# A change to a kernel

A Trainium2 kernel in raw Bass. Each change is traced through the code before it is run; then its result is given, and at the end why.

## The inputs

The reference program's inputs, by name, type and shape:

~~~text
x: float32 [32, 128, 256]
ctx_1024: float32 [32, 128, 256]
mask_BxS2_ik0: int32 [32, 128]
g_xattn: float32 [2]
g_ffn: float32 [2]
L0_xattn_W_Q: float32 [256, 256]
L0_xattn_b_Q: float32 [256]
L0_xattn_W_K: float32 [256, 256]
L0_xattn_b_K: float32 [256]
L0_xattn_W_V: float32 [256, 256]
L0_xattn_b_V: float32 [256]
L0_xattn_W_O: float32 [256, 256]
L0_xattn_b_O: float32 [256]
L0_ffn_router_w: float32 [256, 8]
L0_ffn_router_b: float32 [8]
L0_ffn_W1: float32 [8, 256, 1024]
L0_ffn_b1: float32 [8, 1024]
L0_ffn_W2: float32 [8, 1024, 256]
L0_ffn_b2: float32 [8, 256]
L1_xattn_Wq: float32 [256, 256]
L1_xattn_Wk: float32 [256, 256]
L1_xattn_Wv: float32 [256, 256]
L1_ffn_router_w: float32 [8, 256]
L1_ffn_w_gate: float32 [8, 512, 256]
L1_ffn_w_up: float32 [8, 512, 256]
L1_ffn_w_down: float32 [8, 256, 512]
~~~

## The kernel

This version passes the check below. Parts that the changes do not touch are left out, as marked.

~~~python
from contextlib import ExitStack
import numpy as np
import concourse.bass as bass
from concourse import mybir
F32 = mybir.dt.float32
F32R = mybir.dt.float32r
I32 = mybir.dt.int32
U32 = mybir.dt.uint32
ACT = mybir.ActivationFunctionType
ALU = mybir.AluOpType
AX = mybir.AxisListType
B, S, D, NH, DK = 32, 128, 256, 16, 16
T = B * S
E = 8
F0, F1 = 1024, 512
G = 4
NG = B // G
TS = 256
REG = T + TS
NT = (2 * T - E) // TS + E
ROW = D + 2
ROWS = (D + 1, D + 2)
W0N = 2 * F0 + 8 * D + 8
W1N = 2 * 2 * F1 + 4 * D
EPS = 1e-5
JIT = 0.02
MAGIC = 0x5F3759DF
# ... lines 28 to 34 stand in the diff
C_REG = C_IOTA + 32
C_LT = C_REG + 32
C_TILE = C_LT + 64
C_TOK = C_TILE + NT - E
C_PAD = C_TOK + 2 * B
NC_ = C_PAD + ROW
def constants():
    c = np.zeros((128, NC_), np.float32)
    p = np.arange(128)
    c[:, C_ID:C_ID + 128] = np.eye(128)
    c[:, C_UT:C_UT + 128] = p[:, None] < p[None, :]
    c[:, C_ONE:C_ONE + 128] = 1.0
    c[:, C_CAUS:C_CAUS + 128] = np.where(p[None, :] > p[:, None], NEG_R, 0.0)
    c[:, C_IOTA:C_IOTA + 32] = np.tile(np.arange(E), G)
    c[:, C_REG:C_REG + 32] = np.tile(np.arange(E) * REG, G)
    c[:, C_LT:C_LT + 64] = (np.arange(E)[None, :] <= np.arange(E)[:, None]).reshape(-1)
    c[:, C_TILE:C_TILE + NT - E] = np.arange(NT - E)
# ... lines 52 to 56 left out
class Mark:
    def __init__(self, sem, keys, step=1):
        self.sem, self.step, self.n = sem, step, 0
        self.keys = [k if isinstance(k, tuple) else (k,) for k in keys]
        self.value = {k: (i + 1) * step for i, k in enumerate(self.keys)}
# ... lines 62 to 67 left out
class Chain:
    def __init__(self, sem):
        self.sem, self.n = sem, 0
    def up(self):
        self.n += 1
        return self.sem, 1
    @property
    def now(self):
        return self.sem, self.n
class Once:
    def __init__(self, eng):
        self.eng, self.been = eng, {}
    def wait_ge(self, sem, n):
        if n > self.been.get(sem.name, 0):
            self.eng.wait_ge(sem, n)
            self.been[sem.name] = n
class Part:
# ... lines 85 to 91 stand in the diff
        (self.max, self.index, self.sel, self.gates, self.exp, self.gates2, self.rk, self.rank, self.rows, self.scatter) = (
# ... lines 93 to 99 stand in the diff
    return g if m == 0 and 0 < g < NG else None
def bat(s, k):
    b, m = divmod(s - k, 4)
    return b if m == 0 and 0 <= b < B else None
def program(nc, A):
    ctx = ExitStack()
    with ctx:
        def sb(name, shape, dt=F32):
            return ctx.enter_context(nc.sbuf_tensor(name, shape, dt))
        def mark(name, keys, step=1):
            return Mark(ctx.enter_context(nc.semaphore(name)), keys, step)
        def chain(name):
            return Chain(ctx.enter_context(nc.semaphore(name)))
        xs_d = [nc.dram_tensor(n, (E * REG, m), F32, kind="Internal").ap() for n, m in zip(("xs_scr", "xs1_scr"), ROWS)]
        ys_d = [nc.dram_tensor("ys_scr", (2 * T, D), F32, kind="Internal").ap(), A["out"].rearrange("b s d -> (b s) d")]
        cst = sb("cst", [128, NC_])
# ... lines 116 to 122 stand in the diff
        U2 = sb("U2", [128, W0N + 8])
        U3 = sb("U3", [128, 4096])
        XR = sb("XR", [128, 2, G, ROW])
        OT = sb("OT", [128, 2, 2, 2, 128], F32R)
        U4 = sb("U4", [128, 4 * ROW + 4 * D + 4])
        MK = sb("MK", [128, 2, G, 128], F32R)
        IR = sb("IR", [128, 128], F32R)
        rw = sb("rw", [128, 2, 2, E])
        rb = sb("rb", [128, E])
        bqk = sb("bqk", [128, 3, 2])
        bo = sb("bo", [128, D])
        gt = sb("gt", [128, 4])
        th = sb("th", [128, 4])
        xi = sb("xi", [128, 4, 2], I32)
        xg = sb("xg", [128, 4, 2])
        su = sb("su", [128, NT - E])
        b1s = sb("b1s", [128, 2, 8])
# ... lines 140 to 144 left out
        rec = sb("rec", [128, 2, NH])
# ... lines 146 to 170 left out
        WH = KXR[:, 0:4096]
# ... lines 172 to 178 left out
        KT = U1[:, 0:4096].bitcast(F32R).rearrange("p (r b z m k) -> p r b z m k", r=2, b=G, z=2, m=2)
# ... lines 180 to 184 left out
        PT = U3[:, 1536:3072].rearrange("p (r h k) -> p r h k", r=3, h=4)
# ... lines 186 to 192 left out
        PS = [ctx.enter_context(nc.psum_tensor(f"ps{i}", [128, 512], F32)) for i in range(8)]
        SB_, PTB, OB, BK, BO_, HBK, YB, XB = PS[0:3], PS[3:5], PS[5], PS[6], PS[7], PS[0:4], PS[4:6], PS[6:8]
        ident = cst[:, C_ID:C_ID + 128]
        oview = A["out"].rearrange("b s d -> s b d")
        xin = A["x"].rearrange("b s d -> s b d")
        def xr(g):
            return XR if g < NG - 1 else XR2
        LL = range(2)
        units = [(L, i) for L in LL for i in range(NU)]
        bats = [(L, b) for L in LL for b in range(B)]
        gt2 = [(L, g, t) for L in LL for g in range(NG) for t in range(2)]
        grps = [(L, g) for L in LL for g in range(NG)]
# ... lines 205 to 212 left out
        d_x = [mark(f"d_x{g}", [g], 16) for g in range(NG)]
        d_ctx = [mark(f"d_ctx{r}", [k for k in grps if k[1] % 2 == r], 16) for r in range(2)]
        d_mi = mark("d_mi", range(NG), 16)
        d_k = [mark(f"d_k{r}", [(L, b, h) for L, b in bats if b % 2 == r for h in range(8)], 16) for r in range(2)]
        d_yl = [mark(f"d_yl{r}", [b for b in range(B) if b % 3 == r], 16) for r in range(3)]
        d_out = mark("d_out", range(NG), 16)
        d_sc = [mark(f"d_sc{r}", [(L,) + p.key + (z, j) for L in LL for p in PARTS if p.g % 2 == r for z in range(2) for j in range(p.lo, p.hi)], 16) for r in range(2)]
        d_fw = [mark(f"d_fw{n}", tiles, 16) for n in range(4)]
        d_b1 = [mark(f"d_b1{r}", [i for i in range(NT) if i % 2 == r], 16) for r in range(2)]
        d_fx = [mark(f"d_fx{r}", [k for k in tiles if k[1] % 2 == r], 16) for r in range(2)]
        d_b2 = [mark(f"d_b2{r}", [i for i in range(NT) if i % 2 == r], 16) for r in range(2)]
        d_fy = [mark(f"d_fy{r}", [k for k in tile2 if k[1] % 2 == r], 16) for r in range(2)]
        d_pad = [mark(f"d_pad{x}", LL, 16) for x in range(E)]
        d_w2 = mark("d_w2", range(3), 16)
        s_th, s_bq, s_ir, s_va = (mark(n, [0]) for n in ("s_th", "s_bq", "s_ir", "s_va"))
        s_kz = mark("s_kz", [(L, r) for L in LL for r in range(2)])
        s_wq = mark("s_wq", LL)
        WORDER = ((1, 0, 2, 3), (1, 0, 2))
        s_wh = mark("s_wh", [(L, i) for L in LL for i in WORDER[L]])
        s_wl = mark("s_wl", [(L, i) for L in LL for i in WORDER[L]])
# ... lines 233 to 238 stand in the diff
        a_xt, v_xt, a_q, v_q, a_k, v_k, a_v = (mark(n, gt2) for n in ("a_xt", "v_xt", "a_q", "v_q", "a_k", "v_k", "a_v"))
        a_ct, v_st1 = (mark(n, grps) for n in ("a_ct", "v_st1"))
        p_ct, v_ct = mark("p_ct", [k for k in grps if k != (1, 0)]), mark("v_ct", [(1, 0)])
        v_ln1 = mark("v_ln1", grps)
        p_rs1 = mark("p_rs1", [k for k in grps if k != (1, 0)])
        p_rs2 = mark("p_rs2", [k for k in prts if k[1] < NG - 1])
        p_mf, v_mk = mark("p_mf", range(NG)), mark("v_mk", range(NG))
        v_on, v_xup = mark("v_on", bats), mark("v_xup", bats)
        p_xb, a_ot, v_ot = (mark(n, range(B)) for n in ("p_xb", "a_ot", "v_ot"))
        v_yl = mark("v_yl", range(B))
        v_rs2, a_xr, p_tok, v_lg, v_sel, v_ga1, a_gx, v_ga, v_rk, v_pi = (
            mark(n, prts) for n in ("v_rs2", "a_xr", "p_tok", "v_lg", "v_sel", "v_ga1", "a_gx", "v_ga", "v_rk", "v_pi"))
        v_xr = mark("v_xr", prts)
        a_lt = mark("a_lt", prt2)
        v_pd, v_tl = mark("v_pd", LL), mark("v_tl", LL)
        m_x, a_x, v_x, v_xi = (mark(n, tiles) for n in ("m_x", "a_x", "v_x", "v_xi"))
        m_h, a_h, a_hh, v_h = mark("m_h", hid), mark("a_h", hid), mark("a_hh", hid), mark("v_h", hid)
# ... lines 256 to 262 left out
        v_c, p_c = chain("v_c"), chain("p_c")
# ... lines 264 to 274 left out
        def uses_bk(L):
            out = []
            for s in range(FIRST, LAST):
                for name, at, empty in (("xt", X0, v_xt), ("q", Q0, v_q), ("k", K0, v_k), ("v", V0, a_v)):
                    for n in range(2):
                        if (g := grp(s, at[n])) is not None:
                            out.append(((name, g, n), empty[L, g, n]))
                for p in PARTS:
                    for t in range(2):
                        if s == p.lt[t]:
                            out.append((("lt", p.key, t), a_lt[(L,) + p.key + (t,)]))
                    if s == p.e1:
                        out.append((("lg", p.key), v_lg[(L,) + p.key]))
                    if s == p.rk:
                        out.append((("rk", p.key), v_rk[(L,) + p.key]))
            return out
        before, place = {}, {}
        for L in LL:
            uses, nb = uses_bk(L), L + 1
            for (_, empty), (use, _) in zip(uses, uses[nb:]):
                before[(L,) + use] = empty
            for n, (use, _) in enumerate(uses):
                place[(L,) + use] = (BK, BO_)[n % nb]
            for n in range(2):
# ... lines 299 to 304 stand in the diff
        def ct_low(L, g):
            return (v_ct if (L, g) == (1, 0) else p_ct)[L, g]
        def banks_out(w, L):
            w.wait_ge(*a_p[L, NU - 1])
            w.wait_ge(*a_pt[L, NU - 1])
            w.wait_ge(*v_on[L, B - 1])
            w.wait_ge(*a_v[L, NG - 1, 1])
            w.wait_ge(*v_rk[(L,) + PARTS[-1].key])
            w.wait_ge(*v_lg[(L,) + PARTS[-1].key])
            if L == 0:
                w.wait_ge(*v_xup[0, B - 1])
        def experts_out(w, L):
            w.wait_ge(*m_dn[L, NT - 1, 1])
            w.wait_ge(*m_y[L][L, NT - 1, 1])
            w.wait_ge(*v_h[L, NT - 1, 3])
            w.wait_ge(*p_w3[L, NT - 1])
            w.wait_ge(*d_fy[(NT - 1) % 2][L, NT - 1, 1])
# ... lines 322 to 327 left out
        def pe_proj(e, L, bank, wi, src, m):
            ms = slice(m * 128, m * 128 + 128)
            for t in range(2):
                ins = three(e, bank[:, :], (WR[:, wi, 0, t, ms], WR[:, wi, 1, t, ms]), (src[:, 0, t], src[:, 1, t]), t == 0, t == 1)
            return ins
        def pe_turn(e, w, L, g, t):
            w.wait_ge(*v_ln1[L, g])
            w.wait_ge(*d_cst[0])
            bank = place[L, "xt", g, t]
            for j in range(G):
                ins = e.transpose(bank[:, j * 128:(j + 1) * 128], XN[:, j, t * 128:(t + 1) * 128], ident)
            ins.then_inc(*m_xt(L, g, t))
        def pe_query(e, w, L, g, m):
            w.wait_ge(*s_wl[L, 0])
            w.wait_ge(*v_xt[L, g, 1])
            pe_proj(e, L, place[L, "q", g, m], 0, XT, m).then_inc(*m_q(L, g, m))
        def pe_key(e, w, L, g, m):
            w.wait_ge(*s_wl[L, 1])
            w.wait_ge(*ct_low(L, g))
            pe_proj(e, L, place[L, "k", g, m], 1, CT, m).then_inc(*m_k(L, g, m))
        def pe_value(e, w, L, g, h):
            w.wait_ge(*s_wl[L, 2])
            for j in range(2):
                bs = slice((2 * h + j) * 128, (2 * h + j + 1) * 128)
                for t in range(2):
                    ins = three(e, place[L, "v", g, h][:, j * 256:(j + 1) * 256], (CT[:, 0, t, bs], CT[:, 1, t, bs]),
                                (WR[:, 2, 0, t], WR[:, 2, 1, t]), t == 0, t == 1)
            ins.then_inc(*m_v(L, g, h))
        def pe_first(e, w, L):
            if L == 0:
                w.wait_ge(*s_kz[0, 0])
                for n in range(WARM):
                    e.matmul(PTB[1][:, :], KXR[:, 0:128], KXR[:, 0:512], start=True, stop=True)
            for m in range(2):
                pe_key(e, w, L, 0, m)
            for h in range(2):
                pe_value(e, w, L, 0, h)
            for t in range(2):
                pe_turn(e, w, L, 0, t)
            for m in range(2):
                w.wait_ge(*v_k[L, 0, m])
                pe_query(e, w, L, 0, m)
        def pe_attention(e, w, L):
# ... lines 371 to 380 stand in the diff
                if 0 <= s + 4 < NU:
                    i = s + 4
                    b, m, z = i // 4, (i // 2) % 2, i % 2
                    g, j, bank = b // G, b % G, SB_[i % 3]
                    w.wait_ge(*v_q[L, g, 1])
                    if i < 2:
                        w.wait_ge(*a_v[L, 0, i])
                    w.wait_ge(*d_k[b % 2][L, b, 7])
                    if i >= 3:
                        w.wait_ge(*a_p[L, i - 3])
                    js = slice(j * 128, j * 128 + 128)
                    kh, kl = (KX[:, b % 2, p, m, 4 * z:4 * z + 4, :].rearrange("p h k -> p (h k)") for p in range(2))
                    ins = three(e, bank[:, :], (QR[:, g % 2, 0, m, js], QR[:, g % 2, 1, m, js]), (kh, kl), True, L == 0)
                    if L == 1:
                        w.wait_ge(*v_mk[g])
# ... lines 396 to 401 stand in the diff
                            bank_free(w, L, name, g, n)
                            project(e, w, L, g, n)
                if L == 0 and s == 1:
                    w.wait_ge(*s_bo[0])
# ... lines 406 to 418 stand in the diff
                        ins = three(e, BO_[:, 0:D], (OT[:, b % 2, 0, t, :], OT[:, b % 2, 1, t, :]), (WR[:, 3, 0, t], WR[:, 3, 1, t]), t == 0, t == 1)
                    ins.then_inc(*m_op(b))
                for p in PARTS:
                    k = (L,) + p.key
                    for t in range(2):
                        if s == p.lt[t]:
                            w.wait_ge(*v_xr[k])
                            bank_free(w, L, "lt", p.key, t)
                            for j in range(p.lo, p.hi):
                                ins = e.transpose(place[L, "lt", p.key, t][:, j * 128:(j + 1) * 128], xr(p.g)[:, 0, j, t * 128:(t + 1) * 128], ident)
                            ins.then_inc(*m_lt(*k, t))
                    if s == p.e1:
                        w.wait_ge(*a_lt[k + (1,)])
                        w.wait_ge(*d_small[4])
                        bank_free(w, L, "lg", p.key)
                        for j in range(p.lo, p.hi):
                            for t in range(2):
                                ins = e.matmul(place[L, "lg", p.key][:, j * E:(j + 1) * E], LT[:, t, j * 128:(j + 1) * 128], rw[:, L, t, :], start=t == 0, stop=t == 1)
                        ins.then_inc(*m_lg(*k))
                    if s == p.rk:
                        w.wait_ge(*v_sel[k])
                        bank_free(w, L, "rk", p.key)
                        sv = SEL[:, p.js].rearrange("p g e -> p (g e)")
                        e.matmul(place[L, "rk", p.key][:, 0:p.n * E], cst[:, C_UT:C_UT + 128], sv, start=True, stop=True)
                        e.matmul(place[L, "rk", p.key][:, 32:32 + p.n * E], cst[:, C_ONE:C_ONE + 128], sv, start=True, stop=True).then_inc(*m_rk(*k))
                if 0 <= s - 2 < NU:
                    i = s - 2
                    b, m, z = i // 4, (i // 2) % 2, i % 2
                    g, j = b // G, b % G
                    v = (2 * g + j // 2) % 3
# ... lines 449 to 459 stand in the diff
            w.wait_ge(*d_fx[i % 2][L, i])
            if i >= 2:
                w.wait_ge(*v_x[L, i - 2])
            for t in range(2):
                for a in range(2):
                    ins = e.transpose(bank[:, t * 256 + a * 128:t * 256 + (a + 1) * 128], xt[:, i % 2, a, t * 128:(t + 1) * 128], ident)
            ins.then_inc(*m_x(L, i))
        def pe_up(e, w, L, i):
            w.wait_ge(*v_x[L, i])
            for q in range(4):
                w.wait_ge(*l_w[q // 2][L, i])
                if i:
                    w.wait_ge(*(v_h[1, i - 1, q] if L else a_h[0, i - 1, q]))
                for z in range(2):
                    f = q if L else 2 * q + z
                    for t in range(2):
                        c = t * (F0, F1)[L] + f * 128 + z * L * 2 * F1
# ... lines 477 to 503 left out
        def act_weight(e, w, L, i):
# ... lines 505 to 507 left out
            e.activation(WR[:, i, 0], WS[:, i], ACT.Copy).then_inc(*s_wh(L, i))
        def act_context(e, w, L, g):
# ... lines 510 to 512 left out
            e.activation(CT[:, 0], CX[:, g % 2], ACT.Copy).then_inc(*a_ct(L, g))
        def act_turn(e, w, L, g, t):
# ... lines 515 to 517 left out
            e.activation(XT[:, 0, t], place[L, "xt", g, t][:, :], ACT.Copy).then_inc(*a_xt(L, g, t))
        def act_query(e, w, L, g, m):
# ... lines 520 to 522 left out
            bank = place[L, "q", g, m]
            if L == 0:
                w.wait_ge(*s_bq[0])
                ins = e.activation(QR[:, g % 2, 0, m], bank[:, :], ACT.Identity, bias=bqk[:, 0, m:m + 1])
            else:
                ins = e.activation(QR[:, g % 2, 0, m], bank[:, :], ACT.Copy)
            ins.then_inc(*a_q(L, g, m))
        def act_key(e, w, L, g, m):
            w.wait_ge(*m_k[L, g, m])
            bank4 = place[L, "k", g, m][:, :].rearrange("p (b k) -> p b k", b=G)
            if g >= 2 and m == 0:
                for b in range((g - 1) * G - 2, (g - 1) * G):
                    w.wait_ge(*d_k[b % 2][L, b, 7])
            if L == 0:
                w.wait_ge(*s_bq[0])
                ins = e.activation(KT[:, g % 2, :, 0, m], bank4, ACT.Identity, bias=bqk[:, 1, m:m + 1])
            else:
                ins = e.activation(KT[:, g % 2, :, 0, m], bank4, ACT.Copy)
            ins.then_inc(*a_k(L, g, m))
        def act_value(e, w, L, g, h):
            n = 2 * g + h
            w.wait_ge(*m_v[L, g, h])
# ... lines 545 to 551 stand in the diff
                act_context(e, w, 0, 0)
                act_weight(e, w, 0, 0)
                act_weight(e, w, 0, 2)
            else:
                w.wait_ge(*m_dn[0, NT - 1, 1])
                act_context(e, w, 1, 0)
            for m in range(2):
                act_key(e, w, L, 0, m)
            for h in range(2):
                act_value(e, w, L, 0, h)
            for n in range(2):
                act_turn(e, w, L, 0, n)
            for m in range(2):
                act_query(e, w, L, 0, m)
            if L == 0:
                act_weight(e, w, 0, 3)
                w.wait_ge(*d_small[4])
                e.activation(th[:, :], gt[:, :], ACT.Tanh).then_inc(*s_th(0))
# ... lines 570 to 575 stand in the diff
                    if i >= 3:
                        w.wait_ge(*m_t[L, i - 3])
                    for h in range(4):
                        ins = e.activation(PB[:, i % 3, h], SB_[i % 3][:, h * 128:(h + 1) * 128], ACT.Exp, bias=mx[:, i % 4, h:h + 1], scale=-1.0)
                    ins.then_inc(*a_p(L, i))
                if 0 <= s < NU:
                    i = s
                    w.wait_ge(*m_t[L, i])
                    if i >= 3:
                        w.wait_ge(*m_av[L, i - 3])
                    e.activation(PT[:, i % 3].rearrange("p h k -> p (h k)"), PTB[i % 2][:, :], ACT.Copy).then_inc(*a_pt(L, i))
                if (g := grp(s, -2)) is not None:
                    act_context(e, w, L, g)
                for at, take in ((X0, act_turn), (Q0, act_query), (K0, act_key), (V0, act_value)):
# ... lines 590 to 596 stand in the diff
                    e.activation(OT[:, b % 2, 0].rearrange("p t n -> p (t n)"), BO_[:, 0:256], ACT.Copy).then_inc(*a_ot(b))
                for p in PARTS:
                    k, g, js = (L,) + p.key, p.g, p.js
                    for t in range(2):
                        if s == p.lt[t]:
                            cs = slice(p.lo * 128, p.hi * 128)
                            w.wait_ge(*m_lt[k + (t,)])
                            if p.lo == 0 and g:
                                w.wait_ge(*m_lg[L, g - 1, 0])
                            e.activation(LT[:, t, cs], place[L, "lt", p.key, t][:, cs], ACT.Copy).then_inc(*a_lt(*k, t))
                    if s == p.lt[1]:
                        w.wait_ge(*v_xr[k])
                        if p.lo == 0 and 0 < g < NG - 1:
                            w.wait_ge(*d_sc[(g - 1) % 2][L, g - 1, 0, 1, G - 1])
                        e.activation(xr(g)[:, 1, js, 0:D], xr(g)[:, 0, js, 0:D], ACT.Copy).then_inc(*a_xr(*k))
                    if s == p.exp:
                        if L == 0:
# ... lines 614 to 619 left out
        def pad(e, w, L, x):
            w.wait_ge(*v_pd[L])
            v = e.value_load(pdi[0:1, x:x + 1], min_val=0, max_val=E * REG - TS)
            e.dma_start(xs_d[L][bass.ds(v, TS), :].rearrange("(a p) d -> p a d", a=2),
                        cst[:, C_PAD:C_PAD + ROWS[L]][:, None, :].to_broadcast([128, 2, ROWS[L]])).then_inc(*d_pad[x](L))
        def act_w(e, w, L, i, n):
# ... lines 626 to 628 left out
            e.activation(w_cols(L, WH, n), w_raw(L, n), ACT.Copy).then_inc(*a_w[n](L, i))
        def act_turn_x(e, w, L, i):
# ... lines 631 to 633 left out
            e.activation(XS[i % 2][:, 0], XB[i % 2][:, :], ACT.Copy).then_inc(*a_x(L, i))
        def act_y(e, w, i):
# ... lines 636 to 639 left out
            for a in range(2):
                e.activation(yo[:, i % 2, a], YB[a][:, 0:D], ACT.Copy, scale=xg[:, i % 4, a:a + 1]).then_inc(*a_y(1, i, a))
# ... lines 642 to 654 left out
        def act_hidden_high(e, w, L, i, q):
# ... lines 656 to 659 left out
            if L == 0:
                ins = e.activation(HS[r][:, 0, 2 * q:2 * q + 2], HB[:, r, 2 * q:2 * q + 2], ACT.Copy)
            else:
                ins = e.activation(HS[r][:, 0, q], HBK[q][:, 256:512], ACT.Copy)
            ins.then_inc(*a_hh(L, i, q))
        def act_experts(e, w, L):
            for x in range(1, 4):
                pad(e, w, L, x)
            w.wait_ge(*m_s[L, NU - 1])
            act_w(e, w, L, 0, 0)
            act_w(e, w, L, 0, 1)
            w.wait_ge(*m_t[L, NU - 1])
            w.wait_ge(*m_av[L, NU - 1])
# ... lines 673 to 726 left out
        def dve_turn(e, w, L, g, t):
            w.wait_ge(*a_xt[L, g, t])
            e.tensor_tensor(XT[:, 1, t], place[L, "xt", g, t][:, :], XT[:, 0, t].bitcast(F32), ALU.subtract).then_inc(*v_xt(L, g, t))
        def dve_query(e, w, L, g, m):
            w.wait_ge(*a_q[L, g, m])
            hi, lo, bank = QR[:, g % 2, 0, m].bitcast(F32), QR[:, g % 2, 1, m], place[L, "q", g, m]
            if L == 0:
                ins = e.scalar_tensor_tensor(lo, bank[:, :], bqk[:, 0, m:m + 1], hi, ALU.add, ALU.subtract)
            else:
                ins = e.tensor_tensor(lo, bank[:, :], hi, ALU.subtract)
            ins.then_inc(*v_q(L, g, m))
        def dve_key(e, w, L, g, m):
            w.wait_ge(*a_k[L, g, m])
            bank4 = place[L, "k", g, m][:, :].rearrange("p (b k) -> p b k", b=G)
            hi, lo = KT[:, g % 2, :, 0, m].bitcast(F32), KT[:, g % 2, :, 1, m]
            if L == 0:
                ins = e.scalar_tensor_tensor(lo, bank4, bqk[:, 1, m:m + 1], hi, ALU.add, ALU.subtract)
            else:
                ins = e.tensor_tensor(lo, bank4, hi, ALU.subtract)
            ins.then_inc(*v_k(L, g, m))
        def dve_rests(e, w, L, s):
            for at, rest in ((X0, dve_turn), (Q0, dve_query), (K0, dve_key)):
# ... lines 749 to 759 stand in the diff
            for p in PARTS:
                if s == p.e1:
                    k = (L,) + p.key
                    w.wait_ge(*m_lg[k])
                    lb = place[L, "lg", p.key][:, p.lo * E:p.hi * E].rearrange("p (g e) -> p g e", g=p.n)
                    if L == 0:
                        ins = e.tensor_tensor(LG[:, p.js], lb, rb[:, None, :].to_broadcast([128, p.n, E]), ALU.add)
                    else:
                        ins = e.tensor_copy(LG[:, p.js], lb)
                    ins.then_inc(*v_lg(*k))
                if s == p.rk:
                    k = (L,) + p.key
                    w.wait_ge(*m_rk[k])
                    w.wait_ge(*v_c.now)
                    e.tensor_copy(RK[:, :, 0:p.n], place[L, "rk", p.key][:, 0:64].rearrange("p (z g e) -> p z g e", z=2, g=G)[:, :, 0:p.n]).then_inc(*v_rk(*k))
        def dve_max(e, w, L, p):
            w.wait_ge(*v_lg[(L,) + p.key])
            for j in range(p.lo, p.hi):
                e.max(m8[:, j], LG[:, j]).then_inc(*v_c.up())
        def dve_index(e, w, L, p):
            w.wait_ge(*v_c.now)
            for j in range(p.lo, p.hi):
# ... lines 782 to 784 left out
        def dve_sel(e, w, L, p):
# ... lines 786 to 788 left out
            for z in range(2):
                e.tensor_tensor(MM[:, z, js], io, i8f[:, z, js, None].to_broadcast([128, n, E]), ALU.is_equal).then_inc(*v_c.up())
# ... lines 791 to 794 left out
        def dve_gates(e, w, L, p):
# ... lines 796 to 803 left out
            for z in range(2):
                vb = m8[:, js, z:z + 1].to_broadcast([128, n, E])
# ... lines 806 to 892 left out
        def dve_mask(e, w, g):
# ... lines 894 to 896 left out
            ca = cst[:, None, C_CAUS:C_CAUS + 128].to_broadcast([128, G, 128])
            e.tensor_tensor(MK[:, g % 2], MF, ca, ALU.add).then_inc(*v_mk(g))
        def dve_first(e, w, L):
# ... lines 900 to 923 left out
            for n in range(2):
                dve_norm(e, w, L, 0, n)
            for n in range(2):
                dve_turn(e, w, L, 0, n)
            for m in range(2):
                dve_query(e, w, L, 0, m)
            if L == 0:
                dve_weight(e, w, 0, 3)
                w.wait_ge(*d_cst[0])
                e.tensor_scalar(IR[:, :], ident, NEG_L, None, ALU.mult).then_inc(*s_ir(0))
            e.memset(CR[:, 0], 0.0).then_inc(*v_c.up())
        def dve_attention(e, w, L):
            dve_first(e, w, L)
            for s in range(FIRST, LAST):
                if 0 <= s + 3 < NU:
                    i = s + 3
                    w.wait_ge(*m_s[L, i])
# ... lines 941 to 949 stand in the diff
                        w.wait_ge(*m_ot[b - 2])
                    if L == 0 and b == 0:
                        w.wait_ge(*s_bomm[0])
                    e.tensor_tensor(ON[:, b % 2].rearrange("p (h d) -> p h d", h=NH), o[:, :, 0:16],
                                    rec[:, b % 2, :, None].to_broadcast([128, NH, 16]), ALU.mult).then_inc(*v_on(L, b))
                    if L == 1:
                        w.wait_ge(*v_on[1, b])
                        e.scalar_tensor_tensor(X[:, b], ON[:, b % 2], th[:, 1:2], X[:, b], ALU.mult, ALU.add).then_inc(*v_xup(1, b))
                dve_rests(e, w, L, s - 1)
                for j in range(G):
                    if L == 1 and (g := grp(s, -3 + j)) is not None:
                        dve_add_rows(e, w, g * G + j)
                for j in range(G):
                    if (g := grp(s, -2 + j)) is not None:
                        dve_stats(e, w, L, g * G + j)
                if (g := grp(s, 2)) is not None:
                    dve_rsqrt_start(e, w, 0, slice(0, G)).then_inc(*v_st1(L, g))
                for n in range(2):
                    if (g := grp(s, 4 + n)) is not None:
                        dve_norm(e, w, L, g, n)
                if L == 1 and (g := grp(s, 6)) is not None:
                    dve_mask(e, w, g)
                if L == 0 and s == 1:
                    w.wait_ge(*d_small[4])
                    e.tensor_copy(ON[:, 0].rearrange("p (t n) -> p t n", t=2), bqk[:, 2, :, None].to_broadcast([128, 2, 128])).then_inc(*s_bo(0))
# ... lines 975 to 980 left out
                for p in PARTS:
                    k = (L,) + p.key
                    if s == p.e0:
                        dve_rsqrt_start(e, w, 1, p.js).then_inc(*v_rs2(*k))
                        if p.g == NG - 1:
                            w.wait_ge(*v_rs2[k])
                            rsqrt_steps(e, w, v_c, 1, p.js, (0, 1, 2)).then_inc(*v_c.up())
                    if s in (p.e0 + 2, p.e0 + 3):
                        w.wait_ge(*(p_rs2[k] if p.g < NG - 1 else v_c.now))
                        if p.g == NG - 1 and p.lo == 0:
                            w.wait_ge(*p_ct[L, NG - 1])
                            w.wait_ge(*a_ct[L, NG - 1])
                        elif p.lo == 0 and p.g:
                            w.wait_ge(*d_sc[(p.g - 1) % 2][L, p.g - 1, 0, 1, G - 1])
                            w.wait_ge(*m_lt[L, p.g - 1, 0, 1])
                        mid = (p.lo + p.hi) // 2
                        for j in (range(p.lo, mid), range(mid, p.hi))[s - p.e0 - 2]:
                            ins = e.tensor_scalar(xr(p.g)[:, 0, j, 0:D], X[:, p.g * G + j], mv[:, 1, j, 0:1], rs[:, 1, 1, j:j + 1], ALU.subtract, ALU.mult)
                        if s == p.e0 + 3:
                            ins.then_inc(*v_xr(*k))
                    if s == p.max:
                        dve_max(e, w, L, p)
                    if s == p.index:
                        dve_index(e, w, L, p)
                    if s == p.sel:
                        dve_sel(e, w, L, p)
                    if s == p.gates:
                        dve_gates(e, w, L, p)
                    if s == p.gates2:
                        dve_gates2(e, w, L, p)
                    if s == p.rank:
# ... lines 1012 to 1018 stand in the diff
                    if b >= G:
                        w.wait_ge(*v_xr[L, b // G - 1, 0])
                    e.bn_aggr(mv[:, 1, b % G], st6[:, 1, b % G]).then_inc(*v_c.up())
        def dve_lists(e, w, L):
            w.wait_ge(*v_c.now)
            e.tensor_tensor(tl[:, 3], CR[:, B], cst[:, C_REG:C_REG + E], ALU.add).then_inc(*v_c.up())
            w.wait_ge(*v_c.now)
            e.tensor_copy(pdi[:, :], tl[:, 3]).then_inc(*v_pd(L))
            n, lt, ti = CR[:, B], cst[:, C_LT:C_LT + 64].rearrange("p (a b) -> p a b", a=E), cst[:, C_TILE:C_TILE + NT - E]
            e.tensor_scalar(tli[:, 0], n, float(TS - 1), None, ALU.add).then_inc(*v_c.up())
            w.wait_ge(*v_c.now)
            e.tensor_scalar(tli[:, 1], tli[:, 0], 8, None, ALU.arith_shift_right).then_inc(*v_c.up())
            w.wait_ge(*v_c.now)
            e.tensor_scalar(tl[:, 0], tli[:, 1], -1.0, 0.0, ALU.add, ALU.max).then_inc(*v_c.up())
            w.wait_ge(*v_c.now)
            e.tensor_tensor(tlm[:, :, :], tl[:, 0:1, :].to_broadcast([128, E, E]), lt, ALU.mult).then_inc(*v_c.up())
            w.wait_ge(*v_c.now)
# ... lines 1036 to 1041 left out
            e.tensor_tensor(tge[:, :, :], tv[:, 0, :, None].to_broadcast([128, NT - E, E]),
                            tl[:, 1:2, :].to_broadcast([128, NT - E, E]), ALU.is_ge).then_inc(*v_c.up())
# ... lines 1044 to 1046 left out
            e.tensor_tensor(tge[:, :, :], tge[:, :, :], tl[:, 0:1, :].to_broadcast([128, NT - E, E]), ALU.mult).then_inc(*v_c.up())
# ... lines 1048 to 1060 left out
        def low_w(e, w, L, i, n):
            w.wait_ge(*a_w[n][L, i])
            hi = w_cols(L, WH, n).bitcast(F32)
            e.tensor_tensor(w_cols(L, WL, n), w_raw(L, n), hi, ALU.subtract).then_inc(*l_w[n](L, i))
# ... lines 1065 to 1127 left out
                    dve_weight(e, w, 1, i)
                dve_y(e, w, NT - 1)
        def pool_context(e, w, L, g):
            w.wait_ge(*a_ct[L, g])
            e.tensor_tensor(CT[:, 1], CX[:, g % 2], CT[:, 0].bitcast(F32), ALU.subtract).then_inc(*p_ct(L, g))
        def pool_rsqrt(e, w, L, g):
            w.wait_ge(*v_st1[L, g])
            rsqrt_steps(e, w, p_c, 0, slice(0, G), (0, 1, 2)).then_inc(*p_rs1(L, g))
        def pool_mask(e, w, g):
            w.wait_ge(*d_mi[g])
            if g:
                w.wait_ge(*v_mk[g - 1])
            e.tensor_scalar(MF, MI, -NEG_R, NEG_R, ALU.mult, ALU.add).then_inc(*p_mf(g))
        def pool_attention(e, w, L):
            if L == 1:
                w.wait_ge(*m_dn[0, NT - 1, 1])
                pool_mask(e, w, 0)
# ... lines 1145 to 1151 stand in the diff
            for s in range(FIRST, LAST):
                if (g := grp(s, -2)) is not None:
                    pool_context(e, w, L, g)
                if (g := grp(s, 2)) is not None:
                    pool_rsqrt(e, w, L, g)
                if L == 1 and (g := grp(s, 5)) is not None:
                    pool_mask(e, w, g)
                if L == 0 and (b := bat(s, 6)) is not None:
                    w.wait_ge(*s_bov[0])
                    w.wait_ge(*v_ln1[0, b // G])
                    e.tensor_tensor(X[:, b], X[:, b], bo[:, :], ALU.add).then_inc(*p_xb(b))
                for p in PARTS:
                    k, g = (L,) + p.key, p.g
                    if s == p.e0 and g < NG - 1:
                        w.wait_ge(*v_rs2[k])
                        rsqrt_steps(e, w, p_c, 1, p.js, (0, 1, 2)).then_inc(*p_rs2(*k))
                    if s == p.e0 + (4 if g < NG - 1 else 0):
                        if g < NG - 1:
# ... lines 1170 to 1175 left out
                    for n, (z, j) in enumerate((z, j) for z in range(2) for j in range(p.lo, p.hi)):
# ... lines 1177 to 1182 left out
        def pool_y(e, w, L, i):
# ... lines 1184 to 1187 left out
            elif L == 1:
                w.wait_ge(*d_out[NG - 1])
# ... lines 1190 to 1266 left out
        def sp_first(e, w, L):
            if L == 0:
# ... lines 1269 to 1276 left out
                for n, (dst, src) in enumerate((
# ... lines 1278 to 1289 left out
                sp_keys(e, w, 1, 0)
                sp_rows(e, w, 3)
                sp_keys(e, w, 1, 1)
        def sp_ahead(e):
            for n, name in enumerate(("Wq", "Wk", "Wv")):
                e.dma_start(WS[:, n], A["L1_xattn_" + name].rearrange("(t p) n -> p t n", p=128)).then_inc(*d_w2(n))
        def sp_attention(e, w, L):
            sp_first(e, w, L)
            for s in range(FIRST, LAST):
                if (g := grp(s, -4)) is not None:
                    if (L, g) != (1, 1):
                        sp_context(e, w, L, g)
                    if L == 1:
                        sp_mask(e, w, g)
                if L == 0 and (g := grp(s, -8)) is not None:
                    sp_load_x(e, g)
                if L == 1:
# ... lines 1307 to 1314 stand in the diff
                    sp_keys(e, w, L, b)
                if s == 121:
                    for b in (B - 2, B - 1):
                        w.wait_ge(*d_k[b % 2][L, b, 7])
                    for n in range(4):
                        sp_fetch(e, w, L, 0, n, 0)
        def sp_experts(e, w, L):
            pad(e, w, L, 0)
            for g in (NG - 2, NG - 1):
                lo = 0 if g < NG - 1 else G - 1
                w.wait_ge(*d_sc[g % 2][L, g, lo, 1, G - 1])
            w.wait_ge(*v_xup[L, B - 1])
            if L == 0:
                w.wait_ge(*m_ot[B - 1])
            for i in range(2):
                sp_fetch_x(e, w, L, i)
            if L == 0:
# ... lines 1332 to 1359 left out
        def _(e):
# ... lines 1361 to 1365 left out
            w.wait_ge(*d_out[NG - 1])
        @block.gpsimd
        def _(e):
# ... lines 1369 to 1373 left out
        def _(e):
# ... lines 1375 to 1379 left out
        def _(e):
# ... lines 1381 to 1385 left out
        def _(e):
# ... lines 1387 to 1425 left out
~~~

## The check

Each version is built for the chip and then run in the instruction-level simulator with its race detector on. The run must end, and the outputs must be finite and agree with the reference within bounds. A version can fail by a data race, a semaphore race, a deadlock, NaN or inf, wrong values, a read of memory that it has not written, or a refusal by the build. The simulator fills memory that was never written with NaN and refuses most reads of bytes that still belong to an earlier tile.

## Change 1, to the kernel above

~~~diff
--- before.py
+++ after.py
@@ -28,7 +28,7 @@
 NEG_L, NEG_R = 320000.0, 3125.0
 NPB, NPT = 3, 3
 WARM = 12
-RV = 6
+VC = NH * 17 + 16
 SHIFT = ((0, 0, 0, 0), (0, 0, 0, 0))
 C_ID, C_UT, C_ONE, C_CAUS = 0, 128, 256, 384
 C_IOTA = 512
@@ -85,7 +85,7 @@
     def __init__(self, g, lo, hi):
         self.g, self.lo, self.hi, self.n, self.key = g, lo, hi, hi - lo, (g, lo)
         self.js, self.bs = slice(lo, hi), slice(g * G + lo, g * G + hi)
-        self.e0 = 16 * g + 4 * hi + 8
+        self.e0 = 16 * g + 4 * hi + 9
         late = g >= NG - 2
         self.lt = (self.e0 + 4, self.e0 + 5)
         self.e1 = self.e0 + 6
@@ -93,7 +93,7 @@
             self.e1 + k for k in ((1, 1, 1, 1, 1, 2, 2, 3, 3, 3) if late else (1, 2, 2, 3, 3, 4, 3, 4, 5, 6)))
 PARTS = [Part(g, 0, G) for g in range(NG - 1)] + [Part(NG - 1, 0, G - 1), Part(NG - 1, G - 1, G)]
 NU = 4 * B
-FIRST, LAST = -8, 147
+FIRST, LAST = -8, 148
 X0, Q0, K0, V0 = (6, 7), (8, 9), (0, 2), (10, 11)
 def grp(s, k):
     g, m = divmod(s - k + 16, 16)
@@ -116,7 +116,8 @@
         X = sb("X", [128, B, D])
         KXR = sb("KXR", [128, 2 * 4096], F32R)
         PTR = sb("PTR", [128, 4096], F32R)
-        VA = sb("VA", [128, 3, 2, NH, 17])
+        VA = sb("VA", [128, 3, 2, VC])
+        OS = sb("OS", [128, 512])
         WR = sb("WR", [128, 4, 2, 2, D], F32R)
         QR = sb("QR", [128, 2, 2, 2, 512], F32R)
         U1 = sb("U1", [128, W0N])
@@ -233,6 +234,7 @@
         s_bo, s_bomm, s_bov = (mark(n, [0]) for n in ("s_bo", "s_bomm", "s_bov"))
         m_s, m_t, m_av = (mark(n, units) for n in ("m_s", "m_t", "m_av"))
         m_xt, m_q, m_k, m_v = (mark(n, gt2) for n in ("m_xt", "m_q", "m_k", "m_v"))
+        m_o, a_o = mark("m_o", bats), mark("a_o", bats)
         m_ot, m_op = mark("m_ot", range(B)), mark("m_op", range(B))
         m_lt, m_lg, m_rk = mark("m_lt", prt2), mark("m_lg", prts), mark("m_rk", prts)
         v_mx, a_p, a_pt = (mark(n, units) for n in ("v_mx", "a_p", "a_pt"))
@@ -299,6 +301,20 @@
                 place[L, "k", 0, n] = place[L, "q", 0, n] = (BK, BO_)[n]
                 place[L, "v", 0, n] = SB_[n]
                 place[L, "xt", 0, n] = (SB_[2], PTB[0])[n]
+        pt_place, pt_before, turns = {}, {}, []
+        for s in range(FIRST, LAST):
+            if 0 <= s < NU:
+                turns.append((("p", s), a_pt, s))
+            if (b := bat(s, 6)) is not None:
+                turns.append((("o", b), v_on, b))
+        for n, (use, _, _) in enumerate(turns):
+            pt_place[use] = PTB[n % 2]
+            if n >= 2:
+                pt_before[use] = turns[n - 2][1:]
+        def turn_free(w, L, *use):
+            if use in pt_before:
+                empty, n = pt_before[use]
+                w.wait_ge(*empty[L, n])
         def bank_free(w, *use):
             if use in before:
                 w.wait_ge(*before[use])
@@ -371,10 +387,9 @@
             pe_first(e, w, L)
             for s in range(FIRST, LAST):
                 if 0 <= s < NU:
-                    i, bank = s, PTB[s % 2]
+                    i, bank = s, pt_place["p", s]
                     w.wait_ge(*a_p[L, i])
-                    if i >= 2:
-                        w.wait_ge(*a_pt[L, i - 2])
+                    turn_free(w, L, "p", i)
                     for h in range(4):
                         ins = e.transpose(bank[:, h * 128:(h + 1) * 128], PB[:, i % 3, h], ident)
                     ins.then_inc(*m_t(L, i))
@@ -396,6 +411,13 @@
                         w.wait_ge(*s_ir[0])
                         ins = e.matmul(bank[:, :], IR[:, :], MK[:, g % 2, j:j + 1, :].to_broadcast([128, 4, 128]), start=False, stop=True)
                     ins.then_inc(*m_s(L, i))
+                if (b := bat(s, 6)) is not None:
+                    bank = pt_place["o", b]
+                    w.wait_ge(*a_o[L, b])
+                    turn_free(w, L, "o", b)
+                    for n in range(4):
+                        ins = e.transpose(bank[:, n * 128:(n + 1) * 128], OS[:, n * 128:(n + 1) * 128], ident)
+                    ins.then_inc(*m_o(L, b))
                 for name, at, project in (("xt", X0, pe_turn), ("q", Q0, pe_query), ("k", K0, pe_key), ("v", V0, pe_value)):
                     for n in range(2):
                         if (g := grp(s, at[n])) is not None:
@@ -406,13 +428,13 @@
                     for t in range(2):
                         ins = e.matmul(BO_[:, 0:D], ON[:, 0, t * 128:(t + 1) * 128], WS[:, 3, t], start=t == 0, stop=t == 1)
                     ins.then_inc(*s_bomm(0))
-                if L == 0 and (b := bat(s, 7)) is not None:
+                if L == 0 and (b := bat(s, 8)) is not None:
                     w.wait_ge(*v_on[0, b])
                     w.wait_ge(*(v_xup[0, b - 1] if b else s_bov[0]))
                     for t in range(2):
                         ins = e.transpose(BO_[:, t * 128:(t + 1) * 128], ON[:, b % 2, t * 128:(t + 1) * 128], ident)
                     ins.then_inc(*m_ot(b))
-                if L == 0 and (b := bat(s, 9)) is not None:
+                if L == 0 and (b := bat(s, 10)) is not None:
                     w.wait_ge(*v_ot[b])
                     w.wait_ge(*s_wl[0, 3])
                     for t in range(2):
@@ -449,11 +471,11 @@
                     w.wait_ge(*a_pt[L, i])
                     w.wait_ge(*a_v[L, g, j // 2])
                     if i % 4 == 0 and b:
-                        w.wait_ge(*v_on[L, b - 1])
+                        w.wait_ge(*a_o[L, b - 1])
                     for h in range(4):
-                        hh = 8 * m + 4 * z + h
-                        ins = e.matmul(OB[:, hh * 17:(hh + RV) * 17].rearrange("p (r d) -> p r d", r=RV), PT[:, i % 3, h],
-                                       VA[:, v, j % 2, hh:hh + 1, :].to_broadcast([128, RV, 17]), start=True, stop=True)
+                        hh = 4 * (i % 4) + h
+                        ins = e.matmul(OB[32 * h:32 * h + 32, (i % 4) * 128:(i % 4) * 128 + 128], VA[:, v, j % 2, hh * 17:hh * 17 + 32],
+                                       PT[:, i % 3, h], start=True, stop=True)
                     ins.then_inc(*m_av(L, i))
         def pe_turn_x(e, w, L, i):
             bank = XB[i % 2]
@@ -545,7 +567,7 @@
             w.wait_ge(*s_va[0])
             if n >= 3:
                 w.wait_ge(*m_av[L, 8 * (n - 3) + 7])
-            e.activation(VA[:, n % 3, :, :, 0:16], place[L, "v", g, h][:, :].rearrange("p (b h d) -> p b h d", b=2, h=NH), ACT.Copy).then_inc(*a_v(L, g, h))
+            e.activation(VA[:, n % 3, :, 0:NH * 17].rearrange("p b (h d) -> p b h d", d=17)[:, :, :, 0:16], place[L, "v", g, h][:, :].rearrange("p (b h d) -> p b h d", b=2, h=NH), ACT.Copy).then_inc(*a_v(L, g, h))
         def act_first(e, w, L):
             if L == 0:
                 act_weight(e, w, 0, 1)
@@ -570,6 +592,11 @@
         def act_attention(e, w, L):
             act_first(e, w, L)
             for s in range(FIRST, LAST):
+                if (b := bat(s, 6)) is not None:
+                    w.wait_ge(*m_av[L, 4 * b + 3])
+                    if b:
+                        w.wait_ge(*m_o[L, b - 1])
+                    e.activation(OS[:, :], OB[:, :], ACT.Copy).then_inc(*a_o(L, b))
                 if 0 <= s + 2 < NU:
                     i = s + 2
                     w.wait_ge(*v_mx[L, i])
@@ -590,7 +617,7 @@
                     for n in range(2):
                         if (g := grp(s, at[n])) is not None:
                             take(e, w, L, g, n)
-                if L == 0 and (b := bat(s, 7)) is not None:
+                if L == 0 and (b := bat(s, 8)) is not None:
                     w.wait_ge(*m_ot[b])
                     if b >= 2:
                         w.wait_ge(*m_op[b - 2])
@@ -749,11 +776,11 @@
                 for n in range(2):
                     if (g := grp(s, at[n])) is not None:
                         rest(e, w, L, g, n)
-            if L == 0 and (b := bat(s, 7)) is not None:
+            if L == 0 and (b := bat(s, 8)) is not None:
                 w.wait_ge(*a_ot[b])
                 oh, ol = (OT[:, b % 2, z].rearrange("p t n -> p (t n)") for z in range(2))
                 e.tensor_tensor(ol, BO_[:, 0:256], oh.bitcast(F32), ALU.subtract).then_inc(*v_ot(b))
-            if L == 0 and (b := bat(s, 9)) is not None:
+            if L == 0 and (b := bat(s, 10)) is not None:
                 w.wait_ge(*m_op[b])
                 w.wait_ge(*p_xb[b])
                 e.scalar_tensor_tensor(X[:, b], BO_[:, 0:256], th[:, 0:1], X[:, b], ALU.mult, ALU.add).then_inc(*v_xup(0, b))
@@ -941,9 +968,9 @@
                     if i >= 4:
                         w.wait_ge(*a_p[L, i - 4])
                     e.tensor_reduce(mx[:, i % 4], SB_[i % 3][:, :].rearrange("p (h k) -> p h k", h=4), AX.X, ALU.min).then_inc(*v_mx(L, i))
-                if (b := bat(s, 6)) is not None:
-                    w.wait_ge(*m_av[L, 4 * b + 3])
-                    o = OB[:, 0:272].rearrange("p (h d) -> p h d", d=17)
+                if (b := bat(s, 7)) is not None:
+                    w.wait_ge(*m_o[L, b])
+                    o = pt_place["o", b][:, :].rearrange("p (h d) -> p h d", d=32)
                     e.reciprocal(rec[:, b % 2], o[:, :, 16]).then_inc(*v_c.up())
                     w.wait_ge(*v_c.now)
                     if L == 0 and b >= 2:
@@ -1012,7 +1039,7 @@
                         dve_rank(e, w, L, p)
                     if s == p.rows:
                         dve_rows(e, w, L, p)
-                if (b := bat(s, 11)) is not None:
+                if (b := bat(s, 12)) is not None:
                     w.wait_ge(*v_xup[L, b])
                     e.bn_stats(st6[:, 1, b % G], X[:, b]).then_inc(*v_c.up())
                     w.wait_ge(*v_c.now)
@@ -1145,7 +1172,7 @@
             for r in range(2):
                 e.memset(KXF[:, r], 0.0).then_inc(*s_kz(L, r))
             if L == 0:
-                e.memset(VA[:, :, :, :, 16:17], 1.0).then_inc(*s_va(0))
+                e.memset(VA[:, :, :, :], 1.0).then_inc(*s_va(0))
                 pool_context(e, w, 0, 0)
                 pool_rsqrt(e, w, 0, 0)
                 w.wait_ge(*d_cst[0])
@@ -1307,8 +1334,8 @@
                     for j in range(G):
                         if (g := grp(s, -6 + j)) is not None:
                             sp_rows(e, w, g * G + j)
-                    if s >= 25 and (s - 25) % 16 == 0 and (s - 25) // 16 < NG:
-                        g = (s - 25) // 16
+                    if s >= 26 and (s - 26) % 16 == 0 and (s - 26) // 16 < NG:
+                        g = (s - 26) // 16
                         w.wait_ge(*v_xup[1, (g + 1) * G - 1])
                         e.dma_start(oview[:, g * G:(g + 1) * G, :], X[:, g * G:(g + 1) * G, :]).then_inc(*d_out(g))
                 if (b := bat(s, -8)) is not None and b >= 2:
~~~

### Trace

1. The diff, hunk by hunk.
   - Constants: `RV` is removed and `VC = NH * 17 + 16 = 288` is added.
   - `Part.e0` and `LAST` rise by one.
   - Buffers: `VA` becomes `[128, 3, 2, 288]`, and `OS [128, 512]` is new.
   - Semaphores: `m_o` and `a_o`, keyed by `bats`.
   - A table `turns`, with `pt_place`, `pt_before` and `turn_free`, shares `PTB[0:2]` (PS[3], PS[4]) between uses "p" and "o".
   - PE: the P transpose takes its bank from `pt_place`. A new "o" transpose of `OS` is added. `m_ot` and `m_op` move to offsets 8 and 10. The AV matmul writes `OB[32h:32h+32, ...]`.
   - ACT: `VA` is written through a 272-column view, a new copy goes `OB` to `OS`, and `a_ot` moves to 8.
   - DVE: `v_ot` and `v_xup` move by one, `v_on` moves to 7 and reads the "o" bank, and the statistics move to 12.
   - Pool sets all of `VA` to 1.0. SP stores at `s - 26`.

2. AV shapes. The stationary operand is `VA[..., hh*17:hh*17+32]` and the moving one is `PT[:, i % 3, h]` with 128 columns, so the output is 32 partitions by 128 columns. With `hh = 4*(i%4)+h`, the last head gives 15*17+32 = 287, within 288. The 16 tail columns get 1.0 from the full memset, so none is unwritten. Four heads go to start partitions 0, 32, 64 and 96. The Trainium skill (TensorE page) allows a column tile at each of those. Each matmul has `start=True, stop=True`, so nothing accumulates, and a bit clear in one quadrant leaves data alone.

3. Does the head order survive? `OB[32h+d, u*128+q]` is copied to `OS`, and transpose n puts it at `[q, n*128+32h+d]`. The view `"p (h d) -> p h d", d=32` gives head 4n+h, with d = 16 as the denominator. Columns 17 to 31 are finite surplus and never read. This closes.

4. `OB` and `OS` handover. `m_av[4b+3]` comes in PE step 4b+5. ACT at step 4b+6 waits for it and for `m_o[b-1]`, then copies and raises `a_o`. PE at step 4b+6 waits `a_o[L, b]`, and the AV of unit 4(b+1), in the same step, waits `a_o[L, b]` through `a_o[L, b - 1]` for its own b. Both reuse directions are covered for b = 0, 1 and 31.

5. Shifted stages. The last batch of a part has statistics at 16g+4hi+8, before `e0 = 16g+4hi+9`. `v_xr[g-1]` is issued at 16g+12, in the loop before `bn_aggr` of b = 4g at the same step. The last part has e0 = 137, e1 = 143 and latest printed stage 146, under 148. The SP store for g is at 16g+26, after `v_xup[1, 4g+3]` near 16g+19. `m_ot[b]` at 4b+8 waits `v_xup[0, b-1]`, which DVE reaches in step 4b+7 after `m_op[b-1]` at PE step 4b+6. No cycle shows.

6. The PTB rotation, by hand. For s = 0 to 6 the entries p0 to p6 get n = 0 to 6, so p6 is in PTB[0]. At s = 6, `bat(6, 6)` is 0 and o0 gets n = 7, PTB[1]. Then p7 is n = 8, PTB[0]; p8 is n = 9, PTB[1]; p9 is n = 10, PTB[0]; p10 is n = 11, PTB[1]; o1 is n = 12, PTB[0]; p11 is n = 13, PTB[1]. So p7 to p10 have the opposite parity to s, p11 to p14 agree again, and the pattern alternates each four units.

7. Do all readers follow the table? DVE reads "o" with `pt_place["o", b]`. The reader of "p" is ACT, in lines that lie between two hunks and are unchanged: `e.activation(PT[:, i % 3].rearrange("p h k -> p (h k)"), PTB[i % 2][:, :], ACT.Copy).then_inc(*a_pt(L, i))`. For i = 7 it reads PTB[1], while PE wrote p7 to PTB[0]. For i = 0 to 6 bank and table agree, so the fault starts at unit 7.

8. What does ACT read at i = 7? It waits `m_t[L, 7]` and, since i >= 3, `m_av[L, 4]`. PTB[1] then holds o0, normally: the output of batch 0, not P transposed. The AV of unit 7 uses those values, so the attention of batch 1 is wrong whatever the timing, and finite.

9. Is that access also unordered? DVE reads PTB[1] for o0 in step 7 after `m_o[0]`, with no wait tying it to ACT's read, so ACT and DVE can be in one bank at once. The Trainium skill (PSUM page) counts reads of one bank by two engines as a collision.
   More plainly, PE writes p8 to PTB[1]. Its waits are `a_p[L, 8]` and, through `pt_before["p", 8] = turns[7]`, `v_on[L, 0]`.

10. Could another wait put p8 after `a_pt[7]`? ACT issues the exponential of unit 8 at step 6 (`i = s + 2`), before the copy of unit 7 at step 7, so `a_p[8]` does not imply `a_pt[7]`. `v_on[0]` follows `m_o[0]`, from PE step 6, and `s_bomm`, from step 1. PE's own step 7 has the AV of unit 5, which waits `a_pt[5]`, and the score of unit 11, which waits `a_p[8]`. None reaches `a_pt[7]`. The PE write of PTB[1] and the ACT read of it are therefore unordered. At i = 8 ACT reads PTB[0] and p9 writes it after `a_pt[7]` only, the same fault.

11. Does it deadlock instead? `m_t`, `a_pt`, `m_o` and `v_on` increments all still come in matching order: p8 waits `v_on[0]`, DVE step 7 needs `m_o[0]` and `m_s[10]`, both from PE step 6. The run proceeds. Space grows by 384 + 2048 bytes a partition and two semaphores; the totals rest on lines left out.

12. Weighing. The ACT copy of P keeps `PTB[i % 2]` while PE moved to the shifted rotation. From unit 7 of layer 0 this gives both an unordered write and read on one PSUM bank and certain wrong numbers. The numbers are compared only after the run, while the race detector is on during it and meets the ACT read against DVE's read or PE's next write first. The forecast is a data race, with wrong values as the fallback.

Verdict before the run: it fails with a data race (chance of passing: 3 in 100).

### Result

The version failed with a data race.

~~~text
PsumBankConflict: PSUM bank conflict (core 0): Activation READ(ps4) and the earlier DVE READ(ps4) both use PSUM bank 4, partitions 0-31, and nothing orders them: the earlier instruction is DVE instruction #62 and engine Activation is only synchronized with DVE instructions through #59.
Prior Instruction I-15032 : DVE TensorTensor wait:S[v_c]>=23 out=[dt.float32@U4_set+1536:[[2060, 128], [1, 256]]] in=[dt.float32@ps4_set:[[512, 128], [32, 16], [1, 16]], dt.float32@rec_set:[[32, 128], [1, 16], [0, 16]]] op=AluOpType.mult  update:S[v_on]++1
Current Instruction I-9320 : ACT Activation wait:S[m_av]>=5 out=[dt.float32@U3_set+2048:[[4096, 128], [1, 512]]] in=[dt.float32@ps4_set:[[512, 128], [1, 512]], 0, 1, 0] func=ActivationFunctionType.Copy  update:S[a_pt]++1
~~~

## Trying a fix

Steps 7 to 9 found this. The message's Activation READ(ps4), waiting for m_av>=5, is the PT copy of unit 7 from PTB[1]. The earlier DVE TensorTensor, instruction #62, reads batch 0's o there; Activation is synchronized only through #59. The copy must use pt_place.

~~~diff
--- before.py
+++ after.py
@@ -611,5 +611,5 @@
                     if i >= 3:
                         w.wait_ge(*m_av[L, i - 3])
-                    e.activation(PT[:, i % 3].rearrange("p h k -> p (h k)"), PTB[i % 2][:, :], ACT.Copy).then_inc(*a_pt(L, i))
+                    e.activation(PT[:, i % 3].rearrange("p h k -> p (h k)"), pt_place["p", i][:, :], ACT.Copy).then_inc(*a_pt(L, i))
                 if (g := grp(s, -2)) is not None:
                     act_context(e, w, L, g)
~~~

ACT now reads p7 in PTB[0] after m_t[7]; p8 reuses PTB[1] after v_on[0], and p9 reuses PTB[0] after a_pt[7]. Writer, reader and release then follow one table. No buffer, wait or count changes. What remains is a second fault hidden so far: the shifted stages, such as rk beside the key projection at step 2 of a group, and the lines left out. The printed order there closes, so a pass is likely. Chance of passing: 86 in 100.

The patched version passed the check.

The run confirms that the copy of P was the only line left to mend for this check; the patched version was not run on a chip. It cures the fault: ACT now reads the bank that PE wrote, with no wait added and nothing of the change given up. The pass bears out the hand count of the shifted stages in the simulator, but no run tested one of those hunks alone.

## Why change 1 failed

The deciding rule is in the PSUM page of the Trainium skill and in the message: two engines may not be in one bank and quadrant unordered, two reads included. In the kernel before the change, writer and reader of P both chose the bank by parity, and `a_pt[L, i - 2]` guarded its reuse. The fault is real on a chip too: collisions are possible, and batch 1 gets wrong values on any schedule (not run).

The trace in hindsight. The forecast was right. Steps 6 and 7 decided it: the rotation by hand, then the reader left on `PTB[i % 2]`. Step 9 named the very pair in the message.

Step 10 is false in "p9 writes it after `a_pt[7]` only": p9 also waits `a_p[L, 9]`. That exponential is issued at ACT step 7, before the copy of unit 8 at step 8, so the finding stands.

The second faults, PE's write of p8 against ACT's read and the wrong numbers of batch 1, were not reached by the failing run. The patched version has neither. Its pass also supports, in the simulator, the closures of steps 2 to 5 and the forecast of no deadlock in step 11. The space total in step 11 rested on left-out lines; the build accepted it.

To carry over. When a change moves a PSUM bank choice from index parity to a table, list every reader and writer of those banks, the unchanged lines between hunks included, and compare the bank each one uses at the first index where table and parity part.
